# A change to a kernel

A Trainium2 kernel in raw Bass. Each change is traced through the code before it is run; then its result is given, and at the end why.

## The inputs

The reference program's inputs, by name, type and shape:

~~~text
x: float32 [8, 256, 256]
cond_8: float32 [8, 8]
L0_cond_skill_gate: float32 [8, 256, 1024]
L0_cond_skill_up: float32 [8, 256, 1024]
L0_cond_skill_down: float32 [8, 1024, 256]
L0_cond_shared_gate: float32 [256, 1024]
L0_cond_shared_up: float32 [256, 1024]
L0_cond_shared_down: float32 [1024, 256]
L0_attn_in_proj_weight: float32 [768, 256]
L0_attn_in_proj_bias: float32 [768]
L0_attn_out_w: float32 [256, 256]
L0_attn_out_b: float32 [256]
L0_cond2_W_base: float32 [256, 256]
L0_cond2_b_base: float32 [256]
L0_cond2_As: float32 [8, 16, 256]
L0_cond2_Bs: float32 [8, 256, 16]
L0_ffn_Ws1: float32 [256, 1024]
L0_ffn_bs1: float32 [1024]
L0_ffn_Ws2: float32 [512, 256]
L0_ffn_bs2: float32 [256]
L0_ffn_We1: float32 [12, 256, 1536]
L0_ffn_be1: float32 [12, 1536]
L0_ffn_We2: float32 [12, 768, 256]
L0_ffn_be2: float32 [12, 256]
L0_ffn_Wr: float32 [256, 12]
L0_ffn_br: float32 [12]
~~~

## The kernel

This version passes the check below. Parts that the changes do not touch are left out, as marked.

~~~python
from contextlib import ExitStack
import numpy as np
import concourse.bass as bass
from concourse import mybir
F32 = mybir.dt.float32
F32R = mybir.dt.float32r
I32 = mybir.dt.int32
U32 = mybir.dt.uint32
ALU = mybir.AluOpType
ACT = mybir.ActivationFunctionType
AX_X = mybir.AxisListType.X
ds = bass.ds
P = 128
B, S, D = 8, 256, 256
T = B * S
C = D // P
# ... lines 17 to 20 left out
CHUNK = 3 * PIECE
# ... lines 22 to 24 left out
H, HD = 16, 16
EPS = 1e-3
SG = 4
SGP = S // SG
GRP = 16
NG = SGP // GRP
SGT = SGP * B
# ... lines 32 to 35 left out
ES = 256
# ... lines 37 to 39 left out
BLK = 512
NB = T // BLK
C_ID, C_MASK, C_HEADS = 0, P, 2 * P
C_PAD = C_HEADS + P // HD
# ... lines 44 to 52 left out
S_W, S_ROW, S_N = D, D + 1, D + 2
V_BQ, V_BK, V_OB, V_BB, V_BA, V_BG, V_W = 0, 2, 4, 6, 8, 12, 16
# ... lines 55 to 71 left out
def stage_cond(nc, k):
    with ExitStack() as ctx:
# ... lines 74 to 79 left out
        RING = 4
# ... lines 81 to 103 left out
        x_raw = [sb(f"x_raw{i}", [P, C, S]) for i in range(2)]
# ... lines 105 to 122 left out
        x_in = [sem(f"x_in{i}") for i in range(2)]
# ... lines 124 to 139 left out
        U = ES // P
# ... lines 141 to 143 left out
        def _(sp):
# ... lines 145 to 148 left out
            def first_x(b):
                sp.dma_start(x_raw[b][:, :, :], k.xT[:, :, b * S:(b + 1) * S]).then_inc(x_in[b], 16)
# ... lines 151 to 165 left out
            def next_x(b, half):
                sp.wait_ge(x_lo_ok, b - 1)
                sp.dma_start(x_raw[half][:, :, :], k.xT[:, :, ds(b * S, S)]).then_inc(x_in[half], 16)
            with sp.Fori(0, STEPS - 1) as it:
# ... lines 170 to 175 left out
            sp.dma_start(k.vec_sb[:, :], k.vec).then_inc(par_in, 16)
# ... lines 177 to 184 left out
        def _(pool):
# ... lines 186 to 195 left out
            with pool.Fori(0, NT) as t:
# ... lines 197 to 201 left out
        def _(act):
            act.wait_ge(route, 1)
            act.wait_ge(cond_in, 16)
            act.activation(ex[:, :], cond[:, :], ACT.Exp, bias=neg_top[:, 0:1], accum_out=ex_sum[:, 0:1]).then_inc(exped, 1)
            def weight_heads(slot, raw, landed):
                act.wait_ge(raw_in[raw], landed)
                for i in range(3):
                    act.activation(w_hi[:, slot, i * PIECE:(i + 1) * PIECE],
                                   w_raw[raw][:, i * PIECE:(i + 1) * PIECE], ACT.Copy).then_inc(w_hi_ok, 1)
            def x_heads(half, landed):
                act.wait_ge(x_in[half], landed)
                act.activation(x_hi[half][:, :, :], x_raw[half][:, :, :], ACT.Copy).then_inc(x_hi_ok, 1)
# ... lines 214 to 217 left out
            def step(it, last):
                for q in range(NQ):
                    half, ql = divmod(q, BQ)
                    act.wait_ge(gu_ok, it * NQ + q + 1)
                    act.activation(g_act[q % 2][:, :], ps_g[q % 2][:, :], ACT.Gelu_apprx_tanh).then_inc(gelu_ok, 1)
                    act.wait_ge(hid_ok, it * NQ + q + 3)
                    act.wait_ge(down_ok, it * NQ + q + 1)
                    act.activation(h_hi[q % 2][:, :], hid[q % 2][:, :], ACT.Copy).then_inc(h_hi_ok, 1)
                    n = ql - 1
                    if 0 <= n < XP:
                        if n >= RING:
                            act.wait_ge(down_ok, it * NQ + half * BQ + n + 3)
                        weight_heads(n % RING, n % RING, it * (2 * XP // RING * 16) + 16 * (half * XP // RING + n // RING + 2))
                    if ql == BQ - 2 and not (last and half == 1):
                        x_heads(1 - half, it * 16 + 16 * (1 + half))
            with act.Fori(0, STEPS - 1) as it:
                step(it, False)
            step(STEPS - 1, True)
        @block.vector
        def _(dve):
# ... lines 238 to 251 left out
            then(dve.tensor_tensor(pair_sum[:, :], top[:, 0:1], top[:, 1:2], ALU.add))
# ... lines 253 to 257 left out
            then(dve.tensor_tensor(wk3[:, 1:MLPS], wk1[:, :], wk[:, :], ALU.add))
            def weight_tails(slot, raw, heads):
                for i in range(3):
                    dve.wait_ge(w_hi_ok, heads + i + 1)
                    cols = slice(i * PIECE, (i + 1) * PIECE)
                    dve.tensor_tensor(w_lo[:, slot, cols], w_raw[raw][:, cols], w_hi[:, slot, cols].bitcast(F32),
                                      ALU.subtract).then_inc(w_lo_ok, 1)
            def x_tails(half, b):
                dve.wait_ge(x_hi_ok, b + 1)
                dve.tensor_tensor(x_lo[half][:, :, :], x_raw[half][:, :, :], x_hi[half][:, :, :].bitcast(F32),
# ... lines 268 to 275 left out
            def step(it, last):
                for q in range(NQ):
                    half, ql = divmod(q, BQ)
                    m = ql // COND_PAIRS
                    dve.wait_ge(gelu_ok, it * NQ + q + 1)
                    col = it * (2 * MLPS) + half * MLPS + m
                    w = w_col[:, col:col + 1] if last else w_col[:, ds(col, 1)]
                    dve.scalar_tensor_tensor(hid[q % 2][:, :], ps_u[q % 2][:, :], w, g_act[q % 2][:, :],
                                             ALU.mult, ALU.mult).then_inc(hid_ok, 1)
                    dve.wait_ge(h_hi_ok, it * NQ + q + 1)
                    dve.tensor_tensor(h_lo[q % 2][:, :], hid[q % 2][:, :], h_hi[q % 2][:, :].bitcast(F32),
                                      ALU.subtract).then_inc(h_lo_ok, 1)
                    n = ql - 1
                    if 0 <= n < XP:
                        weight_tails(n % RING, n % RING, it * (6 * XP) + 3 * (COND_PAIRS + half * XP + n))
                    if ql == BQ - 2 and not (last and half == 1):
                        x_tails(1 - half, it * 2 + half + 1)
                    if ql == BQ - 1:
                        b = it * 2 + half
                        dve.wait_ge(down_ok, it * NQ + q + 3)
                        out = k.c_sb[:, b, :, :] if last else k.c_sb[:, ds(b, 1), :, :].rearrange("p o c s -> p (o c) s")
                        dve.tensor_copy(out, ps_d[half][:, :, :]).then_inc(c_ok, 1)
            with dve.Fori(0, STEPS - 1) as it:
                step(it, False)
            step(STEPS - 1, True)
        @block.tensor
        def _(pe):
# ... lines 303 to 339 left out
                        mm = pe.matmul(o, wl, hh, start=False, stop=(ql == BQ - 1 and i == 1), skip_group_check=True)
                mm.then_inc(down_ok, 1)
            gate_up(0, 0)
            pe.wait_ge(ones_in, 16)
            pe.wait_ge(rows_in, 32)
            pe.matmul(ps_w[:, 0:B * MLPS], ident1[0:1, :], w_row[0:1, :], start=True, stop=True).then_inc(w_bc, 1)
            def step(it, last):
                for q in range(NQ):
                    if not (last and q == NQ - 1):
                        gate_up(it, q + 1)
                    down(it, q)
            with pe.Fori(0, STEPS - 1) as it:
                step(it, False)
            step(STEPS - 1, True)
def span(start, n):
    return slice(start, start + n) if isinstance(start, int) else ds(start, n)
def three(pe, o, sh, sl, mh, ml, first, last):
    pe.matmul(o, sh, mh, start=first, stop=False)
    pe.matmul(o, sh, ml, start=False, stop=False)
    return pe.matmul(o, sl, mh, start=False, stop=last)
def stage_attention(nc, k):
    with ExitStack() as ctx:
        def sb(name, shape, dt=F32):
            return ctx.enter_context(nc.sbuf_tensor("b_" + name, shape, dt))
        def ps(name, shape, dt=F32):
            return ctx.enter_context(nc.psum_tensor("b_" + name, shape, dt))
        def sem(name):
            return ctx.enter_context(nc.semaphore("b_" + name))
        ROWS = 32
# ... lines 369 to 374 stand in the diff
        SW = CHUNK // BLK
        w_hi = sb("w_hi", [P, WN], F32R)
        w_lo = sb("w_lo", [P, WN], F32R)
        sh_raw = sb("sh_raw", [P, CHUNK])
        c_hi = sb("c_hi", [P, C, SGT], F32R)
        c_lo = sb("c_lo", [P, C, SGT], F32R)
        x_raw = sb("x_raw", [P, C, B, SGP])
        qq = sb("qq", [P, C, SGT])
        qm = [sb(f"qm{i}", [P, C, 2, P]) for i in range(2)]
        kk = sb("kk", [P, C, SGT])
        v_raw = sb("v_raw", [P, NG, H // 2, 2, HD])
        v_hi = sb("v_hi", [P, NG, H // 2, 2, VW], F32R)
        v_lo = sb("v_lo", [P, NG, H // 2, 2, VW], F32R)
        sm = [sb(f"sm{i}", [P, 4, P]) for i in range(2)]
        sm_hi = [sb(f"sm_hi{i}", [P, 4, P], F32R) for i in range(4)]
        sm_lo = [sb(f"sm_lo{i}", [P, 4, P], F32R) for i in range(4)]
        frame = sb("frame", [P, 2, VW])
        num = sb("num", [P, C, P])
        den = sb("den", [P, C, P])
        rec = sb("rec", [P, C, P])
        an = [sb(f"an{i}", [P, C, P]) for i in range(2)]
        at_hi = sb("at_hi", [P, C, SGT], F32R)
        at_lo = sb("at_lo", [P, C, SGT], F32R)
        o_tmp = [sb(f"o_tmp{i}", [P, SGT]) for i in range(C)]
        ps_a = [ps(f"ps_a{i}", [P, SGT]) for i in range(2)]
        ps_s = [ps(f"ps_s{i}", [P, 4 * P]) for i in range(2)]
        ps_o = [ps(f"ps_o{i}", [VW, NJ, C, P]) for i in range(2)]
        cst_in = sem("cst_in")
        sh_in = sem("sh_in")
        x_in = sem("x_in")
        w_hi_ok = sem("w_hi_ok")
        w_lo_ok = sem("w_lo_ok")
        late_hi_ok = sem("late_hi_ok")
        late_lo_ok = sem("late_lo_ok")
        qm_ok = [sem(f"qm{o}_ok") for o in range(2)]
        zero_ok = sem("zero_ok")
# ... lines 411 to 429 left out
        alo_ok = sem("alo_ok")
        op_ok = sem("op_ok")
        o_ok = sem("o_ok")
        x2_ok = sem("x2_ok")
        block = ctx.enter_context(nc.Block())
        @block.sync
        def _(sp):
            sp.dma_start(sh_raw[:, :], k.shared_w[0]).then_inc(sh_in, 16)
            sp.dma_start(k.cst[:, :], k.consts).then_inc(cst_in, 16)
            x_v = k.xT.rearrange("p c (b s) -> p c b s", b=B)
            with sp.Fori(0, SG) as it:
                sp.wait_ge(x2_ok, it * 2 + 2)
                for c in range(C):
                    sp.dma_start(x_raw[:, c, :, :], x_v[:, c, :, ds(it * SGP, SGP)]).then_inc(x_in, 16)
            sp.wait_ge(cst_in, 16)
            sp.wait_ge(late_lo_ok, PW + SW)
            sp.dma_start(sh_raw[:, :], k.shared_w[1]).then_inc(sh_in, 16)
        def grouped(ap):
            return ap.rearrange("p b (g s) -> p g b s", g=NG)
        def block_of(it, c):
            return grouped(k.c_sb[:, :, c, span(it * SGP, SGP)])
        def by_group(ap):
            return ap.rearrange("p (g b s) -> p g b s", g=NG, b=B)
        def late_piece(i):
            if i < PW:
                cols = slice(i * BLK, (i + 1) * BLK)
                return k.lora_hi[:, cols], k.lora_lo[:, cols], k.attn_raw[:, W_B + i * BLK:W_B + (i + 1) * BLK]
            j, t = divmod(i - PW, SW)
# ... lines 458 to 463 stand in the diff
            pool.sem_inc(alo_ok, 2)
            pool.wait_ge(zero_ok, 3)
            pool.tensor_scalar(v_lo[:, :, :, :, :].rearrange("p g h o d -> p (g h) (o d)"),
                               frame[:, :, :].rearrange("p o d -> p (o d)").unsqueeze(1).broadcast_to(
                                   [P, NG * H // 2, 2 * VW]), 0.0, None, ALU.mult).then_inc(lo_zero_ok, 1)
            pool.wait_ge(lo_zero_ok, 1)
            def value_tails(it):
                for g in range(NG):
                    pool.wait_ge(v_hi_ok, it * NG + g + 1)
                    for o in range(2):
                        cols = slice(o * HD, (o + 1) * HD)
                        ins = pool.tensor_tensor(v_lo[:, g, :, o, cols], v_raw[:, g, :, o, :],
                                                 v_hi[:, g, :, o, cols].bitcast(F32), ALU.subtract)
                    ins.then_inc(v_lo_ok, 1)
            def attended_tails(it, g):
                pool.wait_ge(ahi_ok, it * NG + g + 1)
# ... lines 480 to 500 stand in the diff
                for c in range(C):
                    act.activation(by_group(c_hi[:, c, :]), block_of(it, c), ACT.Copy).then_inc(c_hi_ok, 1)
            def masked(it, n):
                g, j = divmod(n, NJ)
                head = C_HEADS + 2 * j
                act.activation(qm[n % 2][:, :, 0, :], qq[:, :, g * P:(g + 1) * P], ACT.Copy,
                               scale=k.head_sb[:, head:head + 1]).then_inc(qm_ok[0], 1)
            def queries_keys(it):
                for e in range(C):
                    act.wait_ge(pj_ok, it * 8 + e + 1)
                    act.wait_ge(s_ok, it * NS + 1)
                    act.wait_ge(qm_ok[1], it * NS + 1)
                    act.activation(qq[:, e, :], ps_a[e][:, :], ACT.Relu, bias=k.vec_sb[:, V_BQ + e:V_BQ + e + 1]
                                   ).then_inc(qk_ok, 1)
                act.wait_ge(qk_ok, it * 4 + 2)
                masked(it, 0)
                masked(it, 1)
                for e in range(C):
                    act.wait_ge(pj_ok, it * 8 + e + 3)
                    act.activation(kk[:, e, :], ps_a[e][:, :], ACT.Relu, bias=k.vec_sb[:, V_BK + e:V_BK + e + 1]
                                   ).then_inc(qk_ok, 1)
            def value_heads(it):
                for g in range(NG):
                    act.wait_ge(v_ok, it * NG + g + 1)
                    for o in range(2):
                        ins = act.activation(v_hi[:, g, :, o, o * HD:(o + 1) * HD], v_raw[:, g, :, o, :], ACT.Copy)
                    ins.then_inc(v_hi_ok, 1)
            def numerators(it, g):
                act.wait_ge(pv_ok, it * NS + (g + 1) * NJ + 4)
                act.wait_ge(n_ok, it * NG + g + 1)
                for j in range(NJ):
                    ins = act.activation(num[j * ROWS:(j + 1) * ROWS, :, :],
                                         ps_o[g % 2][0:ROWS, j, :, :], ACT.Copy)
                ins.then_inc(num_ok, 1)
# ... lines 535 to 541 stand in the diff
                    act.activation(sm_hi[n % 4][:, :, :], sm[n % 2][:, :, :], ACT.Copy).then_inc(sm_hi_ok, 1)
                    if n + 2 < NS:
                        act.wait_ge(s_ok, it * NS + n + 2)
                        masked(it, n + 2)
                    if n >= NJ + LAG and (n - LAG) % NJ == 0:
# ... lines 547 to 553 stand in the diff
                        if n in (PW, PW + SW):
                            act.wait_ge(sh_in, 16 * ((n - PW) // SW + 1))
                        hi, _, raw = late_piece(n)
                        act.activation(hi, raw, ACT.Copy).then_inc(late_hi_ok, 1)
# ... lines 558 to 572 stand in the diff
                act.activation(w_hi[:, cols], k.attn_raw[:, cols], ACT.Copy).then_inc(w_hi_ok, 1)
# ... lines 574 to 582 stand in the diff
            dve.sem_inc(n_ok, 1)
            dve.sem_inc(den_ok, 2)
            dve.sem_inc(x2_ok, 2)
            dve.sem_inc(qm_ok[1], 1)
            mask = k.head_sb[:, C_MASK:C_MASK + P].unsqueeze(1).broadcast_to([P, 4, P])
            def c_tails(it):
                for c in range(C):
                    dve.wait_ge(c_hi_ok, it * 2 + c + 1)
                    dve.tensor_tensor(by_group(c_lo[:, c, :]), block_of(it, c), by_group(c_hi[:, c, :]).bitcast(F32),
                                      ALU.subtract).then_inc(c_lo_ok, 1)
            def masked(it, n):
                g, j = divmod(n, NJ)
                head = C_HEADS + 2 * j + 1
                dve.tensor_scalar(qm[n % 2][:, :, 1, :], qq[:, :, g * P:(g + 1) * P], k.head_sb[:, head:head + 1],
                                  None, ALU.mult).then_inc(qm_ok[1], 1)
            def first_masked(it):
                dve.wait_ge(qk_ok, it * 4 + 2)
                dve.wait_ge(s_ok, it * NS + 1)
                masked(it, 0)
                masked(it, 1)
            def values(it):
                for g in range(NG):
                    dve.wait_ge(pj_ok, it * 8 + g + 5)
                    dve.tensor_tensor(v_raw[:, g, :, :, :].rearrange("p h o d -> p (h o d)"), ps_a[g % 2][:, 0:D],
                                      k.rows_sb[:, R_BV:R_BV + D], ALU.add).then_inc(v_ok, 1)
            def norm(it, g, part):
                if part == 0:
                    dve.wait_ge(pv_ok, it * NS + (g + 1) * NJ + 4)
                if part < 2:
                    for j in (2 * part, 2 * part + 1):
                        ins = dve.tensor_scalar(den[j * ROWS:(j + 1) * ROWS, :, :], ps_o[g % 2][ROWS:VW, j, :, :],
                                                EPS, None, ALU.max)
                    if part == 1:
                        ins.then_inc(den_ok, 1)
                    return
                if part == 2:
                    dve.wait_ge(den_ok, it * NG + g + 3)
                dve.reciprocal(rec[:, part - 2, :], den[:, part - 2, :]).then_inc(rec_ok, 1)
                if part == 3:
                    dve.wait_ge(rec_ok, it * (2 * NG) + 2 * g + 2)
# ... lines 623 to 629 stand in the diff
                    dve.tensor_tensor(sm[n % 2][:, :, :], ps_s[n % 2][:, :].rearrange("p (h t) -> p h t", h=4), mask,
                                      ALU.mult).then_inc(m_ok, 1)
                    if n + 2 < NS:
# ... lines 633 to 639 stand in the diff
                        hi, lo, raw = late_piece(n)
# ... lines 641 to 661 stand in the diff
                dve.wait_ge(w_hi_ok, i + 1)
                dve.tensor_tensor(w_lo[:, cols], k.attn_raw[:, cols], w_hi[:, cols].bitcast(F32), ALU.subtract
                                  ).then_inc(w_lo_ok, 1)
            first_masked(0)
            dve.wait_ge(zero_ok, 3)
            dve.tensor_copy(v_hi[:, :, :, :, :].rearrange("p g h o d -> p (g h) (o d)"),
# ... lines 668 to 676 stand in the diff
            pe.sem_inc(pv_ok, 4)
            pe.sem_inc(o_ok, 2)
            pe.sem_inc(num_ok, 2)
            def query_key(it, n):
                e, base = n % 2, (n // 2) * D
                if n < 2:
                    if not (isinstance(it, int) and it == 0):
                        pe.wait_ge(o_ok, it * 2 + n - 1)
                else:
                    pe.wait_ge(qk_ok, it * 4 + n - 1)
                for c in range(C):
                    cols = slice(c * 3 * D + base + e * P, c * 3 * D + base + (e + 1) * P)
                    mm = three(pe, ps_a[n % 2][:, :], w_hi[:, cols], w_lo[:, cols], c_hi[:, c, :], c_lo[:, c, :],
                               c == 0, c == C - 1)
                mm.then_inc(pj_ok, 1)
            def value(it, g):
                if g < 2:
                    pe.wait_ge(qk_ok, it * 4 + g + 3)
                else:
                    pe.wait_ge(v_ok, it * NG + g - 1)
                tok = slice(g * P, (g + 1) * P)
                for c in range(C):
                    cols = slice(c * 3 * D + 2 * D, (c + 1) * 3 * D)
                    mm = three(pe, ps_a[g % 2][:, 0:D], c_hi[:, c, tok], c_lo[:, c, tok], w_hi[:, cols], w_lo[:, cols],
                               c == 0, c == C - 1)
                mm.then_inc(pj_ok, 1)
            def scores(it, n):
                g, j = divmod(n, NJ)
                tok = slice(g * P, (g + 1) * P)
                if n == 0:
                    pe.wait_ge(qk_ok, it * 4 + 4)
                pe.wait_ge(qm_ok[0], it * NS + n + 1)
                pe.wait_ge(qm_ok[1], it * NS + n + 2)
                pe.wait_ge(m_ok, it * NS + n + 1)
                for e in range(C):
                    mm = pe.matmul(ps_s[n % 2][:, e * 2 * P:(e + 1) * 2 * P], kk[:, e, tok], qm[n % 2][:, e, :, :],
                                   start=True, stop=True)
                mm.then_inc(s_ok, 1)
            def pv(it, n):
                g, j = divmod(n, NJ)
                if j == 0:
                    pe.wait_ge(num_ok, it * NG + g + 1)
                    pe.wait_ge(den_ok, it * NG + g + 1)
                    pe.wait_ge(v_lo_ok, it * NG + g + 1)
                pe.wait_ge(sm_lo_ok, it * NS + n + 3)
                for e in range(C):
                    for o in range(2):
                        s, pair = 2 * e + o, e * (H // 4) + j
                        out = ps_o[g % 2][:, j, e, :]
                        vh, vl = v_hi[:, g, pair, o, :], v_lo[:, g, pair, o, :]
                        pe.matmul(out, vh, sm_hi[n % 4][:, s, :], start=(j % 2 == 0 and s == 0), stop=False,
                                  skip_group_check=True)
                        pe.matmul(out, vh, sm_lo[n % 4][:, s, :], start=False, stop=False, skip_group_check=True)
                        mm = pe.matmul(out, vl, sm_hi[n % 4][:, s, :], start=False, stop=(o == 1),
                                       skip_group_check=True)
                mm.then_inc(pv_ok, 1)
            def output(it, last):
                pe.wait_ge(alo_ok, it * NG + NG + 2)
                for e in range(C):
                    if not last:
                        pe.wait_ge(v_ok, it * NG + NG + NG - 1 + e)
                    for c in range(C):
                        cols = slice(W_O + c * D + e * P, W_O + c * D + (e + 1) * P)
# ... lines 740 to 750 stand in the diff
                pv(it, NS - 3)
                if not last:
                    query_key(it + 1, 1)
                pv(it, NS - 2)
                pv(it, NS - 1)
                if not last:
                    query_key(it + 1, 2)
                    query_key(it + 1, 3)
# ... lines 759 to 765 stand in the diff
                query_key(0, n)
            for g in range(NG):
# ... lines 768 to 776 stand in the diff
            return ctx.enter_context(nc.sbuf_tensor("c_" + name, shape, dt))
        def ps(name, shape, dt=F32):
            return ctx.enter_context(nc.psum_tensor("c_" + name, shape, dt))
        def sem(name):
            return ctx.enter_context(nc.semaphore("c_" + name))
        A0, L0 = W_A - W_B, W_L - W_B
        U = BLK // P
        router = sb("router", [P, C, E])
        lora_raw = sb("lora_raw", [P, B])
        lora_w = sb("lora_w", [P, B])
        x_hi = sb("x_hi", [P, C, T], F32R)
        x_lo = sb("x_lo", [P, C, T], F32R)
        ha = sb("ha", [P, BLK])
        ha_hi = sb("ha_hi", [P, BLK], F32R)
        ha_lo = sb("ha_lo", [P, BLK], F32R)
        y = sb("y", [P, C, BLK])
        logit = sb("logit", [P, U, E])
        lt = sb("lt", [P, U, E])
        top = sb("top", [P, U, 8])
        top_i = sb("top_i", [P, U, 8], U32)
        idx = sb("idx", [P, U, 2])
        ps_h = ps("ps_h", [P, BLK])
        ps_y = [ps(f"ps_y{i}", [P, BLK]) for i in range(C)]
        ps_l = ps("ps_l", [P, U, E])
        ps_t = [ps(f"ps_t{i}", [P, 2, D]) for i in range(2)]
        par_in = sem("par_in")
        lw_ok = sem("lw_ok")
        x_hi_ok = sem("x_hi_ok")
        x_lo_ok = sem("x_lo_ok")
# ... lines 806 to 821 left out
        def _(sp):
            sp.dma_start(lora_raw[:, :], k.lora_w).then_inc(par_in, 16)
            sp.dma_start(router[:, :, :], k.router).then_inc(par_in, 16)
        def cols_of(it):
            return span(it * BLK, BLK)
        def x2_of(it, c):
            return k.x2[:, c, it * 2:it * 2 + 2, :].rearrange("p b s -> p (b s)")
        @block.gpsimd
        def _(pool):
            pool.sem_inc(y_lo_ok, 2)
            with pool.Fori(0, NB) as it:
# ... lines 833 to 838 left out
        def _(act):
# ... lines 840 to 845 left out
            def outputs(it):
                for o in range(C):
                    act.wait_ge(ym_ok, it * 2 + o + 1)
                    act.wait_ge(y_lo_ok, it * 2 + o + 1)
                    act.activation(y[:, o, :], ps_y[o][:, :], ACT.Identity, bias=k.vec_sb[:, V_BB + o:V_BB + o + 1]
                                   ).then_inc(y_ok, 1)
                for o in range(C):
                    act.wait_ge(y_ok, it * 2 + o + 1)
                    act.activation(k.y_hi[:, o, span(it * BLK, BLK)], y[:, o, :], ACT.Copy).then_inc(y_hi_ok, 1)
            def second_copy(it):
                for i in range(2):
                    act.wait_ge(yn_ok, it * 2 + i + 3)
                    tiles = span(it * U + 2 * i, 2)
# ... lines 859 to 863 left out
            with act.Fori(0, NB - 1) as it:
# ... lines 865 to 870 left out
        def _(dve):
# ... lines 872 to 879 left out
            def hidden(it):
                dve.wait_ge(h_ok, it + 1)
                for b in range(2):
                    cols = slice(b * S, (b + 1) * S)
                    dve.tensor_scalar(ha[:, cols], ps_h[:, cols], lora_w[:, span(it * 2 + b, 1)], None, ALU.mult
# ... lines 885 to 887 left out
            def turned(it):
                for i in range(2):
                    dve.wait_ge(t_ok, it * 2 + i + 1)
                    dve.tensor_copy(k.y_nat[0][:, span(it * U + 2 * i, 2), 0:D], ps_t[i][:, :, :]).then_inc(yn_ok, 1)
            def choices(it):
                tiles = span(it * U, U)
                dve.wait_ge(lm_ok, it + 1)
                dve.tensor_tensor(logit[:, :, :], ps_l[:, :, :],
                                  k.rows_sb[:, R_BR:R_BR + E].unsqueeze(1).broadcast_to([P, U, E]), ALU.add
# ... lines 897 to 924 left out
            with dve.Fori(0, NB - 1) as it:
# ... lines 926 to 929 left out
        def _(pe):
# ... lines 931 to 969 left out
            with pe.Fori(0, NB - 1) as it:
# ... lines 971 to 974 left out
def stage_route(nc, k):
    with ExitStack() as ctx:
# ... lines 977 to 982 left out
        NI = HS // P
        U = BLK // P
        ITP = 2
        cst, vec, rows, one_hot = k.cst, k.vec_sb, k.rows_sb, k.one_hot
# ... lines 987 to 1004 left out
        x_raw = sb("x_raw", [P, C, BLK])
# ... lines 1006 to 1013 left out
        ps_a = [ps(f"ps_a{i}", [P, BLK]) for i in range(2)]
# ... lines 1015 to 1017 left out
        x_in = sem("x_in")
# ... lines 1019 to 1035 left out
        def _(sp):
            out_v = k.out[0:T, :].rearrange("(t p) d -> p t d", p=P)
            def load(it):
                for c in range(C):
                    sp.dma_start(x_raw[:, c, :], k.x2[:, c, span(it * 2, 2), :].rearrange("p b s -> p (b s)")
                                 ).then_inc(x_in, 16)
            def store(it):
                for i in range(2):
                    sp.wait_ge(base_ok, it * 2 + i + 3)
                    sp.dma_start(out_v[:, span(it * U + 2 * i, 2), :], base[i][:, :, :]).then_inc(base_out[i], 16)
# ... lines 1046 to 1048 left out
            with sp.Fori(0, NB - 1) as it:
# ... lines 1050 to 1056 left out
        def _(pool):
# ... lines 1058 to 1064 left out
        def _(act):
            act.activation(ex[:, :], k.dif[:, :], ACT.Exp).then_inc(exped, 1)
            with act.Fori(0, NB) as it:
                for i in range(NI):
                    act.wait_ge(ag_ok, it * NI + i + 1)
                    act.activation(g_act[i % 2][:, :], ps_g[i % 2][:, :], ACT.Gelu, bias=vec[:, V_BG + i:V_BG + i + 1]
# ... lines 1071 to 1075 left out
        def _(dve):
# ... lines 1077 to 1083 left out
            dve.tensor_tensor(both[:, :, :], one_hot[0][:, :, :], one_hot[1][:, :, :], ALU.add).then_inc(both_ok, 1)
            dve.wait_ge(exped, 1)
            then(dve.tensor_scalar(ex1[:, :], ex[:, :], 1.0, None, ALU.add))
# ... lines 1087 to 1093 left out
            then(dve.tensor_tensor_scan(inc[:, :, :].rearrange("p e t -> p (e t)"), cst[:, C_SEG:C_SEG + TT * E],
                                        tot[:, :, :].rearrange("p e t -> p (e t)"), 0.0, ALU.mult, ALU.add))
# ... lines 1096 to 1098 left out
            then(dve.tensor_reduce(tiles[:, :], more[:, :, :], AX_X, ALU.add))
            then(dve.tensor_tensor_scan(tend[:, :], cst[:, C_ONE:C_ONE + E], tiles[:, :], 0.0, ALU.mult, ALU.add))
            then(dve.tensor_tensor(tbeg[:, :], tend[:, :], tiles[:, :], ALU.subtract))
            then(dve.tensor_scalar(sbase[:, :], tbeg[:, :], float(ES), None, ALU.mult))
            then(dve.tensor_tensor(slot[:, :, :], ps_r[0][:, :, :], exc[:, :, :].rearrange("p e t -> p t e"), ALU.add))
            then(dve.tensor_tensor(slot2[:, :, :], slot[:, :, :], sbase[:, :].unsqueeze(1).broadcast_to([P, TT, E]), ALU.add))
# ... lines 1105 to 1107 left out
            for j in range(2):
                ins = dve.tensor_reduce(posf[j][:, :], mine[j][:, :, :], AX_X, ALU.add)
# ... lines 1110 to 1114 left out
            then(dve.tensor_reduce(npast[:, :], past[:, :, :], AX_X, ALU.add))
            then(dve.tensor_scalar(k.tile_e[:, :], npast[:, :], float(E - 1), None, ALU.min))
            with dve.Fori(0, NB) as it:
                for i in range(NI):
                    dve.wait_ge(gelu_ok, it * NI + i + 1)
                    dve.scalar_tensor_tensor(hid[i % 2][:, :], ps_a[i % 2][:, :], vec[:, V_BA + i:V_BA + i + 1],
                                             g_act[i % 2][:, :], ALU.add, ALU.mult).then_inc(hid_ok, 1)
# ... lines 1122 to 1125 left out
                for i in range(2):
                    dve.wait_ge(base_out[i], it * 16 + 16)
                    dve.tensor_tensor(base[i][:, :, :], ps_o[i][:, :, :],
                                      rows[:, R_BS2:R_BS2 + D].unsqueeze(1).broadcast_to([P, 2, D]), ALU.add
                                      ).then_inc(base_ok, 1)
        @block.tensor
        def _(pe):
            pe.sem_inc(down_ok, 2)
            def act_gate(it, i):
                j, t = divmod(i, ITP)
                pe.wait_ge(hid_ok, it * NI + i + 1)
                tok = span((it + i // NI) * BLK, BLK)
                i, j = i % NI, j % (NI // ITP)
                for dst, off in ((ps_a[i % 2], 0), (ps_g[i % 2], PIECE)):
# ... lines 1140 to 1146 left out
            def down(it, i):
# ... lines 1148 to 1151 left out
                for u in range(U):
# ... lines 1153 to 1155 left out
                    last = i == NI - 1
                    pe.matmul(o, hh, wh, start=False, stop=False, skip_group_check=True)
                    pe.matmul(o, hh, wl, start=False, stop=False, skip_group_check=True)
                    mm = pe.matmul(o, hl, wh, start=False, stop=last, skip_group_check=True)
                mm.then_inc(down_ok, 1)
            def residual(it):
                pe.wait_ge(x_in, it * 32 + 32)
                pe.wait_ge(base_ok, it * 2 + 2)
                for u in range(U):
                    for c in range(C):
                        mm = pe.matmul(ps_o[u // 2][:, u % 2, c * P:(c + 1) * P], x_raw[:, c, u * P:(u + 1) * P],
                                       cst[:, C_ID:C_ID + P], start=(u % 2 == 0 and c == 0), stop=False,
                                       skip_group_check=True)
                mm.then_inc(res_ok, 1)
# ... lines 1170 to 1175 left out
            def step(it, last):
                for i in range(NI):
                    if not (last and i == NI - 1):
                        act_gate(it, i + 1)
                    if i == 0:
                        residual(it)
                    down(it, i)
            with pe.Fori(0, NB - 1) as it:
                step(it, False)
            step(NB - 1, True)
def stage_experts(nc, k):
    with ExitStack() as ctx:
# ... lines 1188 to 1194 left out
        RING = 2 * NP
        NQ = 2 * NP
        STEPS = NT // 2
        U = ES // P
        assert NT == 2 * STEPS + 1
# ... lines 1200 to 1205 left out
        x_raw = [sb(f"x_raw{i}", [P, U, S_N]) for i in range(2)]
# ... lines 1207 to 1216 left out
        ps_a = [ps(f"ps_a{i}", [P, 2, ES]) for i in range(2)]
# ... lines 1218 to 1222 left out
        x_in = [sem(f"x_in{i}") for i in range(2)]
# ... lines 1224 to 1243 left out
        def peeled(engine, pair):
            for q in range(NP):
                pair(0, q)
            with engine.Fori(0, STEPS - 1) as it:
# ... lines 1248 to 1251 left out
        def is_last(it, q, tiles=1):
# ... lines 1253 to 1256 left out
        def _(sp):
            def tile(it, half):
                t = it * 2 + half
                tt = span(t, 1)
                e = sp.value_load(k.tile_e[0:1, tt], min_val=0, max_val=E - 1)
                sp.wait_ge(meta_ok, t + 1)
                sp.dma_start(x_raw[half][:, :, :], x_v[:, tt, :, :].rearrange("p o u d -> p (o u) d")
                             ).then_inc(x_in[half], 16)
# ... lines 1265 to 1269 left out
            with sp.Fori(0, STEPS) as it:
# ... lines 1271 to 1274 left out
        def _(pool):
# ... lines 1276 to 1278 left out
            def bias(it, half):
                e = pool.value_load(k.tile_e[0:1, span(it * 2 + half, 1)], min_val=0, max_val=E - 1)
                pool.dma_start(b2[half % 2][:, :], k.be2[ds(e, 1), :].broadcast_to([P, D])
                               ).then_inc(b_in[half % 2], 16)
            def may_take(it, half):
                pool.wait_ge(x_in[half % 2], it * 16 + 16 * (1 + half // 2))
                pool.wait_ge(t_ok, it * 2 + half + 3)
            def take(it, half):
                b = half % 2
                pool.tensor_copy(wgt[b][:, :].unsqueeze(2), x_raw[b][:, :, S_W:S_ROW])
                pool.tensor_copy(row[b][:, :].unsqueeze(2), x_raw[b][:, :, S_ROW:S_N].bitcast(U32)
# ... lines 1290 to 1301 left out
            def add(it, half):
                b = half % 2
                for u in range(U):
                    pool.indirect_dma_start(out=k.out, out_offset=bass.IndirectOffsetOnAxis(ap=row[b][:, u:u + 1], axis=0),
                                            in_=yo[b][:, u, :], in_offset=None, compute_op=ALU.add).then_inc(added, 16)
# ... lines 1307 to 1313 left out
            def pair(it, q):
# ... lines 1315 to 1325 left out
                if j == 0:
                    weighted_bias(it, half)
                    if not is_last(it, q):
                        if not is_first(it, q):
                            pool.wait_ge(b2w_ok, it * 2 + half)
                        bias(it, half + 1)
                if j == 1 and not is_first(it, q):
                    add(it, half - 1)
# ... lines 1334 to 1337 left out
            bias(0, 0)
# ... lines 1339 to 1344 left out
            add(STEPS, 0)
            pool.wait_ge(added, NT * 32)
        @block.scalar
        def _(act):
# ... lines 1349 to 1356 left out
            def pair(it, q):
# ... lines 1358 to 1360 left out
                for i in range(2):
                    act.activation(g_act[q % 2][:, i, :], ps_g[q % 2][:, i, :], ACT.Gelu,
                                   bias=b1[:, q % RING, 2 + i:3 + i]).then_inc(gelu_ok, 1)
# ... lines 1364 to 1379 left out
        def _(dve):
# ... lines 1381 to 1394 left out
            def copy_out(it, half):
# ... lines 1396 to 1399 left out
                for u in range(U):
                    ins = dve.scalar_tensor_tensor(yo[b][:, u, :], ps_o[b][:, u, :], wgt[b][:, u:u + 1], b2w[b][:, u, :],
                                                   ALU.mult, ALU.add)
                ins.then_inc(yo_ok, 1)
            def pair(it, q):
                half, j = divmod(q, NP)
                dve.wait_ge(a_ok, it * NQ + q + 1)
                for i in range(2):
                    dve.wait_ge(gelu_ok, it * (2 * NQ) + 2 * q + i + 1)
                    dve.scalar_tensor_tensor(hid[q % 2][:, i, :], ps_a[q % 2][:, i, :], b1[:, q % RING, i:i + 1],
                                             g_act[q % 2][:, i, :], ALU.add, ALU.mult).then_inc(hid_ok, 1)
# ... lines 1411 to 1426 left out
        def _(pe):
            pe.sem_inc(t_ok, 2)
            pe.sem_inc(down_ok, 2)
            def turn(it, half):
                pe.wait_ge(x_in[half % 2], it * 16 + 16 * (1 + half // 2))
                pe.wait_ge(x_lo_ok, it * 2 + half + 1)
                for u in range(U):
                    for c in range(C):
                        mm = pe.transpose(ps_t[:, c, u * P:(u + 1) * P], x_raw[half % 2][:, u, c * P:(c + 1) * P], ident)
                mm.then_inc(t_ok, 1)
            def gate_up(it, q):
# ... lines 1438 to 1443 left out
                for dst, off, ok in ((ps_g[q % 2], PIECE, g_ok), (ps_a[q % 2], 0, a_ok)):
# ... lines 1445 to 1477 left out
def program(nc, ins, out):
# ... lines 1479 to 1482 left out
    with ExitStack() as ctx:
# ... lines 1484 to 1487 left out
        with ExitStack() as inner:
            def sb(name, shape, dt=F32):
                return inner.enter_context(nc.sbuf_tensor(name, shape, dt))
            k.vec_sb = sb("vec_sb", [P, V_W])
# ... lines 1492 to 1496 left out
            k.x2 = sb("x2", [P, C, B, S])
# ... lines 1498 to 1510 left out
def constants():
# ... lines 1512 to 1520 left out
    a[:, C_HEADS:C_PAD] = np.arange(P)[:, None] // HD == np.arange(P // HD)
# ... lines 1522 to 1574 left out
~~~

## The check

Each version is built for the chip and then run in the instruction-level simulator with its race detector on. The run must end, and the outputs must be finite and agree with the reference within bounds. A version can fail by a data race, a semaphore race, a deadlock, NaN or inf, wrong values, a read of memory that it has not written, or a refusal by the build. The simulator fills memory that was never written with NaN and refuses most reads of bytes that still belong to an earlier tile. The race detector takes semaphore waits and drains, with what follows from them, as order. Queue order serves between TensorE's matmuls and transposes, except in the row-tile case below; on another engine it does not order a compute instruction's write after an earlier compute instruction's read, whatever the distance. It also counts as data races, when nothing orders them, two engines on one PSUM bank and 32-partition quadrant, reads included; two matmuls from different row tiles of one tiling mode into one bank and quadrant; and two Pool instructions in which different Q7 cores both read or both write the same 16 partitions, the cores being counted from each operand's start partition. A wait on an engine's compute instruction covers its earlier compute instructions. Most reads of SBUF or PSUM bytes last written under another tensor's name are refused, padding included.

## Change 1, to the kernel above

~~~diff
--- before.py
+++ after.py
@@ -369,6 +369,7 @@
         NJ = P // ROWS
         NS = NG * NJ
         LAG = 3
+        assert SG > 2
         WN = W_B
         VW = 2 * ROWS
         PW = (W_W - W_B) // BLK
@@ -458,6 +459,11 @@
             cols = slice(t * BLK, (t + 1) * BLK)
             return k.sh_hi[:, j, cols], k.sh_lo[:, j, cols], sh_raw[:, cols]
         LATE = PW + 2 * SW
+        def blocks(engine, step):
+            step(0, None, False)
+            with engine.Fori(1, SG - 1) as it:
+                step(it, it - 1, False)
+            step(SG - 1, SG - 2, True)
         @block.gpsimd
         def _(pool):
             pool.sem_inc(sm_lo_ok, 2)
@@ -480,21 +486,22 @@
                 cols = slice(g * P, (g + 1) * P)
                 pool.tensor_tensor(at_lo[:, :, cols], an[g % 2][:, :, :], at_hi[:, :, cols].bitcast(F32), ALU.subtract
                                    ).then_inc(alo_ok, 1)
-            def step(it, last):
+            def step(it, before, last):
                 for n in range(NS):
                     pool.wait_ge(sm_hi_ok, it * NS + n + 1)
                     pool.tensor_tensor(sm_lo[n % 4][:, :, :], sm[n % 2][:, :, :], sm_hi[n % 4][:, :, :].bitcast(F32),
                                        ALU.subtract).then_inc(sm_lo_ok, 1)
+                    if n == 3 and before is not None:
+                        attended_tails(before, NG - 1)
                     if n >= 2 * NJ + LAG and (n - LAG) % NJ == 0:
                         attended_tails(it, (n - LAG) // NJ - 2)
                 attended_tails(it, NG - 2)
-                attended_tails(it, NG - 1)
-                if not last:
+                if last:
+                    attended_tails(it, NG - 1)
+                else:
                     value_tails(it + 1)
             value_tails(0)
-            with pool.Fori(0, SG - 1) as it:
-                step(it, False)
-            step(SG - 1, True)
+            blocks(pool, step)
         @block.scalar
         def _(act):
             def c_heads(it):
@@ -535,7 +542,13 @@
             def attended_heads(it, g):
                 act.wait_ge(n_ok, it * NG + g + 2)
                 act.activation(at_hi[:, :, g * P:(g + 1) * P], an[g % 2][:, :, :], ACT.Copy).then_inc(ahi_ok, 1)
-            def step(it, last):
+            def output(it):
+                for e in range(C):
+                    act.wait_ge(op_ok, it * 2 + e + 1)
+                    act.wait_ge(x2_ok, it * 2 + e + 1)
+                    act.activation(o_tmp[e][:, :], ps_a[e][:, :], ACT.Identity, bias=k.vec_sb[:, V_OB + e:V_OB + e + 1]
+                                   ).then_inc(o_ok, 1)
+            def step(it, before, last):
                 for n in range(NS):
                     act.wait_ge(m_ok, it * NS + n + 3)
                     act.wait_ge(pv_ok, it * NS + n + 1)
@@ -547,7 +560,13 @@
                         if n >= 2 * NJ + LAG:
                             attended_heads(it, (n - LAG) // NJ - 2)
                         numerators(it, (n - LAG) // NJ - 1)
-                    if not last and n == 1:
+                    if n == 0 and before is not None:
+                        numerators(before, NG - 1)
+                    if n == 3 and before is not None:
+                        attended_heads(before, NG - 1)
+                    if n == 7 and before is not None:
+                        output(before)
+                    if not last and n == 4:
                         act.wait_ge(pj_ok, it * 8 + 8)
                         c_heads(it + 1)
                     if last and n < LATE:
@@ -558,15 +577,12 @@
                 if not last:
                     queries_keys(it + 1)
                 attended_heads(it, NG - 2)
-                numerators(it, NG - 1)
-                attended_heads(it, NG - 1)
-                if not last:
+                if last:
+                    numerators(it, NG - 1)
+                    attended_heads(it, NG - 1)
+                    output(it)
+                else:
                     value_heads(it + 1)
-                for e in range(C):
-                    act.wait_ge(op_ok, it * 2 + e + 1)
-                    act.wait_ge(x2_ok, it * 2 + e + 1)
-                    act.activation(o_tmp[e][:, :], ps_a[e][:, :], ACT.Identity, bias=k.vec_sb[:, V_OB + e:V_OB + e + 1]
-                                   ).then_inc(o_ok, 1)
             c_heads(0)
             for i in range(WN // BLK):
                 cols = slice(i * BLK, (i + 1) * BLK)
@@ -574,9 +590,7 @@
             queries_keys(0)
             act.wait_ge(ones_ok, 1)
             value_heads(0)
-            with act.Fori(0, SG - 1) as it:
-                step(it, False)
-            step(SG - 1, True)
+            blocks(act, step)
         @block.vector
         def _(dve):
             dve.sem_inc(m_ok, 2)
@@ -623,7 +637,13 @@
                     dve.wait_ge(num_ok, it * NG + g + 3)
                     dve.wait_ge(alo_ok, it * NG + g + 1)
                     dve.tensor_tensor(an[g % 2][:, :, :], num[:, :, :], rec[:, :, :], ALU.mult).then_inc(n_ok, 1)
-            def step(it, last):
+            def residual(it):
+                dve.wait_ge(x_in, it * 32 + 32)
+                for e in range(C):
+                    dve.wait_ge(o_ok, it * 2 + e + 3)
+                    dve.tensor_tensor(grouped(k.x2[:, e, :, span(it * SGP, SGP)]), by_group(o_tmp[e][:, :]),
+                                      grouped(x_raw[:, e, :, :]), ALU.add).then_inc(x2_ok, 1)
+            def step(it, before, last):
                 for n in range(NS):
                     dve.wait_ge(s_ok, it * NS + n + 2)
                     dve.wait_ge(sm_lo_ok, it * NS + n + 1)
@@ -633,7 +653,11 @@
                         masked(it, n + 2)
                     if n >= NJ + LAG:
                         norm(it, *divmod(n - NJ - LAG, 4))
-                    if not last and n == 3:
+                    if n < 4 and before is not None:
+                        norm(before, NG - 1, n)
+                    if n == 8 and before is not None:
+                        residual(before)
+                    if not last and n == 5:
                         c_tails(it + 1)
                     if last and n < LATE:
                         dve.wait_ge(late_hi_ok, n + 1)
@@ -641,21 +665,13 @@
                         dve.tensor_tensor(lo, raw, hi.bitcast(F32), ALU.subtract).then_inc(late_lo_ok, 1)
                 for m in range(NS - NJ - LAG, NS - 4):
                     norm(it, *divmod(m, 4))
-                if not last:
+                if last:
+                    for part in range(4):
+                        norm(it, NG - 1, part)
+                    residual(it)
+                else:
                     first_masked(it + 1)
-                for part in range(4):
-                    norm(it, NG - 1, part)
-                if not last:
                     values(it + 1)
-                dve.wait_ge(x_in, it * 32 + 32)
-                for e in range(C):
-                    dve.wait_ge(o_ok, it * 2 + e + 3)
-                    dve.tensor_tensor(grouped(k.x2[:, e, :, span(it * SGP, SGP)]), by_group(o_tmp[e][:, :]),
-                                      grouped(x_raw[:, e, :, :]), ALU.add).then_inc(x2_ok, 1)
-            dve.memset(frame[:, :, :], 0.0).then_inc(zero_ok, 1)
-            dve.wait_ge(zero_ok, 1)
-            for o in range(2):
-                dve.memset(frame[:, o, ROWS + o * HD:ROWS + (o + 1) * HD], 1.0).then_inc(zero_ok, 1)
             c_tails(0)
             for i in range(WN // BLK):
                 cols = slice(i * BLK, (i + 1) * BLK)
@@ -668,9 +684,7 @@
                             frame[:, :, :].rearrange("p o d -> p (o d)").unsqueeze(1).broadcast_to(
                                 [P, NG * H // 2, 2 * VW])).then_inc(ones_ok, 1)
             values(0)
-            with dve.Fori(0, SG - 1) as it:
-                step(it, False)
-            step(SG - 1, True)
+            blocks(dve, step)
         @block.tensor
         def _(pe):
             pe.sem_inc(s_ok, 1)
@@ -740,11 +754,13 @@
                         mm = three(pe, ps_a[e][:, :], w_hi[:, cols], w_lo[:, cols], at_hi[:, c, :], at_lo[:, c, :],
                                    c == 0, c == C - 1)
                     mm.then_inc(op_ok, 1)
-            def step(it, last):
+            def step(it, before, last):
                 for n in range(NS):
                     scores(it, n)
                     if n >= LAG:
                         pv(it, n - LAG)
+                    if n == 6 and before is not None:
+                        output(before, False)
                 if not last:
                     pe.wait_ge(c_lo_ok, it * 2 + 4)
                     query_key(it + 1, 0)
@@ -759,7 +775,8 @@
                 if not last:
                     for g in range(NG):
                         value(it + 1, g)
-                output(it, last)
+                else:
+                    output(it, True)
             pe.wait_ge(c_lo_ok, 2)
             for n in range(4):
                 pe.wait_ge(w_lo_ok, 2 + n // 2)
@@ -768,9 +785,7 @@
                 value(0, g)
             pe.wait_ge(ones_ok, 1)
             pe.wait_ge(w_lo_ok, WN // BLK)
-            with pe.Fori(0, SG - 1) as it:
-                step(it, False)
-            step(SG - 1, True)
+            blocks(pe, step)
 def stage_lora(nc, k):
     with ExitStack() as ctx:
         def sb(name, shape, dt=F32):
~~~

### Trace

1. Hunks in order.
   - `assert SG > 2` is added.
   - `blocks(engine, step)` is added: block 0 as Python, `Fori(1, SG - 1)`, then block `SG - 1`.
   - Pool: `step` gains `before`. The last group's `attended_tails` (`at_lo`, `alo_ok`) moves into the next block at n == 3.
   - Act: a new `output` (`ps_a`, `o_tmp`, `op_ok`, `x2_ok`, `o_ok`). `numerators`, `attended_heads` and `output` of `before` run at n = 0, 3 and 7. `c_heads` moves from n == 1 to n == 4.
   - DVE: a new `residual` (`x_in`, `o_ok`, `k.x2`, `x2_ok`). The last group's `norm` goes to n < 4, `residual` to n == 8, and `c_tails` from n == 3 to n == 5. The next hunk deletes three statements on `frame` and `zero_ok`.
   - PE: `output(before, False)` runs after n == 6 (`ps_a`, `at_hi`, `at_lo`, `op_ok`). The loops become `blocks`.

2. Constants: SGP = 256 // 4 = 64, NG = 64 // 16 = 4, NJ = 128 // 32 = 4, NS = 16, LAG = 3, SGT = 512. `SG > 2` holds with SG = 4. The `Fori(1, 3)` loop runs it = 1, 2 with before = 0, 1. The last call is step(3, 2, True). The first call has before None, so no carried work runs. `span` takes an int or an expression, and `x2` is indexed through it, so it and it - 1 are both handled.

3. Does the carried numerator find its counts? `numerators(before, 3)` waits for `pv_ok` b * 16 + 20. PE seeds 4 and has done 16(b + 1) pv, which makes 16b + 20. It also waits for `n_ok` 4b + 4. The seed of 1 plus norms of groups 0 to 2 of block b gives 4b + 4, and those norms stand before the new block, the last of them in the tail `for m in range(9, 12)`. `num_ok` then reaches 2 + 4b + 4 = 4b + 6, which is what `dve.wait_ge(num_ok, it * NG + g + 3)` asks at g = 3. The counts agree.

4. Does act at n = 3 block DVE? `attended_heads(before, 3)` waits for `n_ok` 4b + 5, and DVE gives that in norm part 3 at its own n = 3. DVE gets there needing `s_ok` it * 16 + 5 and `sm_lo_ok` it * 16 + 4. The seed of 2 on `sm_lo_ok` means only two tails of this block are needed, n = 0 and 1, which Pool does before its own n == 3 item. `masked(it, 5)` on DVE follows the same counters. No circle here.

5. Does PE's `output` at n == 6 wait on something behind itself? It waits for `alo_ok` 4b + 6: the seed of 2 plus 4(b + 1) tails, the last from Pool at n == 3. Pool needs `ahi_ok` from act at n = 3, which rests on scores up to n = 5 or so, already issued. Its `v_ok` wait at e = 1 is 4b + 8, which `values(b + 1)` filled before the new block. Act's `output` waits for `op_ok` at n = 7, and DVE's `residual` waits for `o_ok` 2b + 4 at n = 8. The order PE 6, act 7, DVE 8 runs forward.

6. Is `ps_a` reused safely? `query_key(it + 1, 0)` waits for `o_ok` 2(it + 1) - 1 = 2it + 1. Output(it - 1) with e = 0 brings it to 2 + 2(it - 1) + 1 = 2it + 1, so the act read of `ps_a[0]` is done. For it = 0 the wait is for 1 and the seed of 2 meets it. No output was issued yet, and the value reads of `ps_a` precede `v_ok`, `v_hi_ok` and `v_lo_ok`, which `pv` waits on. That closes.

7. The deleted lines next. They were `dve.memset(frame[:, :, :], 0.0).then_inc(zero_ok, 1)`, `dve.wait_ge(zero_ok, 1)`, and the loop of two `dve.memset(frame[:, o, ROWS + o * HD:...], 1.0).then_inc(zero_ok, 1)`. Which waits went with them? Only the wait for 1 was removed. Two others stay in printed lines:
   - Pool's preamble: `pool.wait_ge(zero_ok, 3)`, before `v_lo` is filled from `frame`.
   - DVE after `first_masked(0)`: `dve.wait_ge(zero_ok, 3)`, before `tensor_copy` of `frame` into `v_hi`, which raises `ones_ok`.

8. Is there another increment of `zero_ok`? Old lines 411 to 429 lie among the semaphore declarations, between `zero_ok = sem("zero_ok")` and `alo_ok = sem("alo_ok")`, before the Block opens. All other lines of this stage are printed or stand in the diff. The `sem_inc` calls there seed `sm_lo_ok`, `alo_ok`, `m_ok`, `n_ok`, `den_ok`, `x2_ok`, `qm_ok[1]`, `s_ok`, `pv_ok`, `o_ok` and `num_ok`. No one seeds `zero_ok`, and no added line of the diff raises it or writes `frame`. It stays at 0.

9. The run to the stop. DVE does `c_tails(0)`, the `w_lo` loop and `first_masked(0)`, then stands at `zero_ok` >= 3 for ever. Pool stands at its own wait before `lo_zero_ok` and `value_tails(0)`. `values(0)` is behind DVE's wait, so `v_ok` does not rise. Act finishes `queries_keys(0)` and stands at `act.wait_ge(ones_ok, 1)`. PE issues values 0 and 1, then waits for `v_ok` 1 at g = 2. SP is in its `Fori`: it = 0 passes on the seed of 2, and it = 1 waits for `x2_ok` 4. All five engines stand.

10. Would another fault be met first? Reads of the unwritten `frame` sit behind the two blocked waits, so neither NaN nor an unwritten read is reached. The lines run before the stop are the old prelude, in the old order, and none of the moved block code has begun. The new operands use the same engines and memories as before, so no printed line points to a refusal.

11. Weighing: the moved pipeline counts agree, but the deletion leaves two waits for 3 on a semaphore that nothing raises, and that holds on every schedule. The forecast is a hang in the attention stage's prelude, with DVE and Pool on `zero_ok` and the rest behind them.

Verdict before the run: it deadlocks (chance of passing: 2 in 100).

### Result

The version deadlocked.

~~~text
DeadlockException: Deadlock detected!
simulate(): machine quiescent with 35 timeline(s) still parked — deadlock:
  core 0 I-3637: parked on SemWait { wait: SyncWait { sync_type: semaphore, id: 137, ant_name: Some("b_zero_ok"), wait_mode: sem_ge_imm, wait_value: Some(3), wait_reg: None }, receive_overhead_ns: 35 }
  core 0 I-3886: parked on SemWait { wait: SyncWait { sync_type: semaphore, id: 139, ant_name: Some("b_ones_ok"), wait_mode: sem_ge_imm, wait_value: Some(1), wait_reg: None }, receive_overhead_ns: 4 }
  core 0 I-4449: parked on SemWait { wait: SyncWait { sync_type: semaphore, id: 137, ant_name: Some("b_zero_ok"), wait_mode: sem_ge_imm, wait_value: Some(3), wait_reg: None }, receive_overhead_ns: 7 }
  core 0 I-5042: parked on SemWait { wait: SyncWait { sync_type: semaphore, id: 144, ant_name: Some("b_v_ok"), wait_mode: sem_ge_imm, wait_value: Some(1), wait_reg: None }, receive_overhead_ns: 29 }
[cut]
~~~

## Trying a fix

Steps 7 to 9 of the trace found this fault: I-3637 and I-4449 park on b_zero_ok for 3, the two waits named there, I-3886 on b_ones_ok for 1 and I-5042 on b_v_ok for 1. A repair can restore the three deleted frame statements before c_tails(0).

~~~diff
--- before.py
+++ after.py
@@ -673,4 +673,8 @@
                     first_masked(it + 1)
                     values(it + 1)
+            dve.memset(frame[:, :, :], 0.0).then_inc(zero_ok, 1)
+            dve.wait_ge(zero_ok, 1)
+            for o in range(2):
+                dve.memset(frame[:, o, ROWS + o * HD:ROWS + (o + 1) * HD], 1.0).then_inc(zero_ok, 1)
             c_tails(0)
             for i in range(WN // BLK):
~~~

The three memsets raise zero_ok to 3 and write frame before either reader, so both parked waits pass and ones_ok and v_ok follow. No count of the moved pipeline changes. The remaining risk is a second fault that the prelude's hang hid: the carried numerators, norms and output have not run yet, and an order between them could be a race. The traced counts of steps 3 to 6 agree, which weighs towards a pass. Chance of passing: 85 in 100.

The patched version deadlocked.

~~~text
DeadlockException: Deadlock detected!
simulate(): machine quiescent with 19 timeline(s) still parked — deadlock:
  core 0 I-3835: parked on SemWait { wait: SyncWait { sync_type: semaphore, id: 149, ant_name: Some("b_sm_hi_ok"), wait_mode: sem_ge_imm, wait_value: Some(55), wait_reg: None }, receive_overhead_ns: 35 }
  core 0 I-3837: parked on DeviceAcquire { device: Engine { engine: Pool, component: WAIT_STAGE }, role: OTHER, parts: DeviceParts { mask: 65535, mode: 0 } }
  core 0 I-3839: parked on DeviceAcquire { device: Engine { engine: Pool, component: WAIT_STAGE }, role: OTHER, parts: DeviceParts { mask: 65535, mode: 0 } }
  core 0 I-3841: parked on DeviceAcquire { device: Engine { engine: Pool, component: WAIT_STAGE }, role: OTHER, parts: DeviceParts { mask: 65535, mode: 0 } }
[cut]
~~~

### A second try, on top of the first

The first cause held: zero_ok is no longer named, and a fault that it hid now shows. I-3835 waits for sm_hi_ok 55 = 3 * 16 + 6 + 1, Pool's wait at n = 6 of the last block. So act did n = 5 but not n = 6; likely PW + SW is 5 and act stands there at its wait for sh_in 32. SP sends the second sh_raw load only after its Fori, whose it = 3 waits for x2_ok 8, the seed of 2 plus residual(0) to residual(2). The change moved residual(2) to DVE's n == 8 of the last block, behind act's output(2) at n == 7, which closes a circle. The repair can free the sh_raw load from that wait. Issuing it before the last x_raw load does so, and leaves all moved work in place.

~~~diff
--- before.py
+++ after.py
@@ -439,11 +439,14 @@
             sp.dma_start(k.cst[:, :], k.consts).then_inc(cst_in, 16)
             x_v = k.xT.rearrange("p c (b s) -> p c b s", b=B)
-            with sp.Fori(0, SG) as it:
+            def load_x(it):
                 sp.wait_ge(x2_ok, it * 2 + 2)
                 for c in range(C):
-                    sp.dma_start(x_raw[:, c, :, :], x_v[:, c, :, ds(it * SGP, SGP)]).then_inc(x_in, 16)
+                    sp.dma_start(x_raw[:, c, :, :], x_v[:, c, :, span(it * SGP, SGP)]).then_inc(x_in, 16)
+            with sp.Fori(0, SG - 1) as it:
+                load_x(it)
             sp.wait_ge(cst_in, 16)
             sp.wait_ge(late_lo_ok, PW + SW)
             sp.dma_start(sh_raw[:, :], k.shared_w[1]).then_inc(sh_in, 16)
+            load_x(SG - 1)
         def grouped(ap):
             return ap.rearrange("p b (g s) -> p g b s", g=NG)
~~~

SP now needs only late_lo_ok PW + SW, which DVE gives before act's second sh_in wait, so act reaches output(2), residual(2) brings x2_ok to 8, and the last x_raw load lifts x_in to 128 for residual(3). Both buffers keep their waits before being overwritten, and no count or space changes. What remains is a fault in the last block's tail or a later stage; the tail keeps its old order, so that risk is small. Chance of passing: 90 in 100.

The patched version passed the check.

The run confirms that both hangs are gone; the patched version was not run on a chip. The patch cures the second fault and gives up no part of the change: DVE raises `x2_ok` to 8 after its first PW + SW late pieces, so the wait for `late_lo_ok` gives the last `x_raw` load no new order. The reload could instead go on act's queue behind `late_lo_ok` (not tried). PW + SW = 5 was a guess at left-out lines; the shown part of the message names only Pool's wait, and the pass with SP's order alone changed bears out the circle through SP. The last forecast's "needs only late_lo_ok PW + SW" leaves out `sp.wait_ge(cst_in, 16)`.

## Why change 1 failed

The rule for the first fault comes from the code: a wait needs increments that reach its value. The Trainium skill's page on debugging hangs names unsatisfiable semaphore waits as a usual cause, so a chip would hang too (not run). Before the change, the two kept waits were met by the memsets that stood just before `c_tails(0)`.

The second fault has another rule: a queue issues in order, so a load placed behind a wait inherits that wait. The increments existed, yet the one that SP needed stood behind work that waited for SP's own second `sh_raw` load. Before the change, block 2 ran its output and residual at its own end. SP's Fori was therefore free to finish before the last block's late pieces asked for the second `sh_raw` load. Carrying that work into the last block took this protection away.

The trace in hindsight. The forecast was right, and by a real cause. Step 7 decided it by listing the waits that outlived the deleted memsets; step 8 found no other increment, and step 9 followed the stop. Step 8 leaned on left-out lines among the semaphore declarations, and the first run bore it out.

The counts of steps 3 to 6 come out the same when recounted, but step 5 followed the order "PE 6, act 7, DVE 8" without the late pieces. In the last block act has a wait for SP's second `sh_raw` load before n = 7, and SP still waited there for the residual at n == 8. Step 11's "the moved pipeline counts agree" was thus too little to show that the pipeline runs to its end. Step 5 is also loose where it says scores up to n = 5 or so: `s_ok` it * 16 + 5 with the seed of 1 means scores 0 to 3. The patched version keeps the moved pipeline and ran it through.

To carry over. When a change removes lines that raise a semaphore, recount every remaining wait on it against the increments and seeds left. When a change moves work between loop bodies, follow the moved increments through every engine that waits for them, in the first and the last block too, the DMA queue and what it issues next included.
